# A change to a kernel

A Trainium2 kernel in raw Bass. Each change is traced through the code before it is run; then its result is given, and at the end why.

## The inputs

From the reference program:

~~~python
kernel_name = 'mk_adaln_ffn_d1_seqx_r4_c89a0a'
_drawn_inputs = setup_inputs
def setup_inputs(seed: int=0):
    np.random.seed(seed)
    _w = jnp.asarray
    def _rec_inputs():
        import jax
        import jax.numpy as jnp
        _rk = jax.random.key(seed)
        x = 7.22e-05 + 1 * jax.random.normal(jax.random.fold_in(_rk, 1), (16, 256, 512), jnp.float32)
        _lenS = 256 - jax.random.randint(jax.random.fold_in(_rk, 7), (16,), 0, max(1, 256 // 4) + 1, jnp.int32)
        _lenS2 = 256 - jax.random.randint(jax.random.fold_in(_rk, 8), (16,), 0, max(1, 256 // 4) + 1, jnp.int32)
        cond_2048 = jax.random.bernoulli(jax.random.fold_in(_rk, 11), 0.5063, (16, 512)).astype(jnp.float32)
        return (x, cond_2048)
    x, cond_2048 = _rec_inputs()
    def _L0_cond_setup():
        import jax, jax.numpy as jnp
        import numpy as np
        NH = 8
        NEG = -1e+30
        key = jax.random.key(seed)
        k1, k2, k3, k4 = jax.random.split(key, 4)
        B, D, T = (4, 256, 512)
        x = jax.random.normal(k1, (B, D, T), dtype=jnp.float32)
        mask = jax.random.randint(k2, (B, T), 0, 2).astype(jnp.float32)
        lim = float(np.sqrt(6.0 / (D + D)))
        Wq = jax.random.uniform(k3, (D, D), dtype=jnp.float32, minval=-lim, maxval=lim)
        Wo = jax.random.uniform(k4, (D, D), dtype=jnp.float32, minval=-lim, maxval=lim)
        return {'x': x, 'mask': mask, 'Wq': Wq, 'Wo': Wo}
    _L0_cond_all = _L0_cond_setup()
    _L0_cond_in = {k: v for k, v in _L0_cond_all.items() if k in ('Wq', 'Wo')}
    del _L0_cond_all
    def _L0_ffn_setup():
        import jax, jax.numpy as jnp
        import numpy as np
        B, S, D, I, E, K = (4, 256, 512, 256, 8, 2)
        key = jax.random.key(seed)
        ks = jax.random.split(key, 7)
        def w(k, shape, fan_in):
            return jax.random.normal(k, shape, dtype=jnp.float32) * fan_in ** (-0.5)
        return {'hidden_states': jax.random.normal(ks[0], (B, S, D), dtype=jnp.float32), 'router_w': w(ks[1], (D, E), D), 'gate_up_w': w(ks[2], (E, D, 2 * I), D), 'down_w': w(ks[3], (E, I, D), I), 'shared_gate_w': w(ks[4], (D, I), D), 'shared_up_w': w(ks[5], (D, I), D), 'shared_down_w': w(ks[6], (I, D), I)}
    _L0_ffn_all = _L0_ffn_setup()
    _L0_ffn_in = {k: v for k, v in _L0_ffn_all.items() if k in ('router_w', 'gate_up_w', 'down_w', 'shared_gate_w', 'shared_up_w', 'shared_down_w')}
    del _L0_ffn_all
    return {'x': x, 'cond_2048': cond_2048, 'L0_cond_Wq': _L0_cond_in['Wq'], 'L0_cond_Wo': _L0_cond_in['Wo'], 'L0_ffn_router_w': _L0_ffn_in['router_w'], 'L0_ffn_gate_up_w': _L0_ffn_in['gate_up_w'], 'L0_ffn_down_w': _L0_ffn_in['down_w'], 'L0_ffn_shared_gate_w': _L0_ffn_in['shared_gate_w'], 'L0_ffn_shared_up_w': _L0_ffn_in['shared_up_w'], 'L0_ffn_shared_down_w': _L0_ffn_in['shared_down_w']}
def setup_inputs(seed=0):
    import zlib
    import numpy as np
    out = dict(_drawn_inputs(seed))
    spreads = {}
    factors = {}
    for name, (base, spread) in spreads.items():
        noise = np.random.default_rng([zlib.crc32(name.encode()), seed]).standard_normal(out[name].shape)
        drawn = base * np.exp(spread * noise) if base else spread * noise
        out[name] = jnp.asarray(drawn.astype(out[name].dtype))
    for name, factor in factors.items():
        out[name] = (out[name] * factor).astype(out[name].dtype)
    return out
~~~

## The kernel

This version passes the check below. Parts that the changes do not touch are left out, as marked.

~~~python
from contextlib import ExitStack
import numpy as np
import concourse.bass as bass
from concourse import mybir
ALU = mybir.AluOpType
ACT = mybir.ActivationFunctionType
AX = mybir.AxisListType
F32 = mybir.dt.float32
F32R = mybir.dt.float32r
I32 = mybir.dt.int32
P = 128
BANK = 512
DK = 32
# ... lines 14 to 24 stand in the diff
    return [m for m in MISC
            if not (kind == FIRST and m[0].startswith("prev"))
            and not (kind == PENULT and m[0] == "proj0")
            and not (kind == LAST and m[0] in ("proj0", "proj1", "v0", "max0"))]
def in_bank(uses, name):
    return [m[0] for m in uses if m[-1] == BANK_OF[name]]
def misc_count(b, kind, name):
    before = len(in_bank(MISC_SETUP, name))
    if kind != FIRST:
        middles = b - 2 if kind == LAST else b - 1
        before = before + len(in_bank(misc_list(FIRST), name)) + len(in_bank(misc_list(MIDDLE), name)) * middles
    if kind == LAST:
        before = before + len(in_bank(misc_list(PENULT), name))
    return before + in_bank(misc_list(kind), name).index(name)
def setup_count(name):
    return in_bank(MISC_SETUP, name).index(name)
# ... lines 41 to 44 left out
def build(nc, x, cond, wq, wo, router_w, gate_up_w, down_w, sh_gate_w, sh_up_w, sh_down_w, out):
    B, D, T = x.shape
    E, _, F2 = gate_up_w.shape
    I = F2 // 2
    KD = D // P
    KT = T // P
    NQ = T // P
    G = D // P
    TOKENS = B * D
    TT = TOKENS // P
# ... lines 55 to 57 left out
    with ctx:
        def sb(name, shape, dt=F32):
            return ctx.enter_context(nc.sbuf_tensor(name, shape, dt))
        def sem(name):
            return ctx.enter_context(nc.semaphore(name))
        bank = [ctx.enter_context(nc.psum_tensor(f"bank{i}", [P, BANK], F32)) for i in range(8)]
# ... lines 64 to 68 left out
        shared_loaded = sem("shared_loaded")
        attention = ExitStack()
        ctx.enter_context(attention)
        def sb(name, shape, dt=F32):
            return attention.enter_context(nc.sbuf_tensor(name, shape, dt))
        HPU = 4
        NJ = HPU * NQ
# ... lines 76 to 78 left out
        R_MASK, R_MAX = 3 * DK, 3 * DK + 1
        K_LOGIT, K_ALL = 3 * DK, R_MAX + 2
        STACK_LOADS, MASK_LOADS, MAX_LOADS, SPLIT_STORES = 16 * 6, 16 * 2, 16 * 2, 16 * 2
        ADDS = 6
        logit_bank, key_bank, ctx_bank, misc = bank[0:2], bank[2:4], bank[4:6], bank[6:8]
        w_nat = sb("w_nat", [P, 2, KD, D])
# ... lines 85 to 94 stand in the diff
        qm = sb("qm", [P, T])
        q_hi = [sb(f"q_hi{g}", [P, T], F32R) for g in range(G)]
        q_lo = [sb(f"q_lo{g}", [P, T], F32R) for g in range(G)]
        q_stack = [[sb(f"q_stack{par}_{g}", [P, HPU, T], F32R) for g in range(G)] for par in range(2)]
        k_stack = [[sb(f"k_stack{par}_{g}", [P, HPU, T], F32R) for g in range(G)] for par in range(2)]
# ... lines 100 to 104 left out
        probsT = sb("probsT", [P, NJ, T])
        key_sum = [sb(f"key_sum{g}", [P, HPU, T]) for g in range(G)]
        sums_turned = sb("sums_turned", [P, T // DK, DK])
        inv_sum = sb("inv_sum", [P, T // DK])
        inv_wide = sb("inv_wide", [P, T])
# ... lines 110 to 122 stand in the diff
        max_loaded = [[sem(f"max_loaded{par}_{g}") for g in range(G)] for par in range(2)]
        ident_cleared = sem("ident_cleared")
        ident_ready = sem("ident_ready")
        ones_ready = sem("ones_ready")
        written = [sem(f"misc_written{i}") for i in range(2)]
        emptied = [sem(f"misc_emptied{i}") for i in range(2)]
        qm_ready = sem("qm_ready")
        hi_ready = sem("hi_ready")
        lo_ready = sem("lo_ready")
        logits_written = sem("logits_written")
        logits_reduced = sem("logits_reduced")
        max_hi_ready = sem("max_hi_ready")
        keys_written = sem("keys_written")
        probs_ready = sem("probs_ready")
        weighed = sem("weighed")
        added = sem("added")
        inv_chain = sem("inv_chain")
        normalised = sem("normalised")
        hidden_stored = sem("hidden_stored")
        pool_waits_passed = sem("pool_waits_passed")
        sp_waits_passed = sem("sp_waits_passed")
# ... lines 144 to 152 left out
        def is_int(n, m):
            return isinstance(n, int) and n == m
        def exists(kind, g, du):
            return not (kind == PENULT and g + du > 3) and not (kind == LAST and g + du > 1)
        def place(b, par, g, du):
            db, gg = divmod(g + du, G)
            return b + db, (par + db) % 2, gg
        def nth(b, par, each):
            return (b - par) // 2 * each + each if isinstance(b, int) else each // 2 * b + (each - each // 2 * par)
        def tail(name):
# ... lines 163 to 179 stand in the diff
                    b2, par2, _ = place(b, par, g, -2)
                    sp.wait_ge(stack_loaded[par2][g], nth(b2, par2, STACK_LOADS))
                    passed()
                ready, src, dst = ((hi_ready, q_hi, hi_dram), (lo_ready, q_lo, lo_dram))[part]
                sp.wait_ge(ready, u + 1)
                passed()
                sp.dma_start(dst[g, :, :, :].rearrange("h d t -> (h d) t"), src[g][:, :].bitcast(F32))\
                    .then_inc(split_stored, 16)
            def load_stacks(b, par, g):
                u = 2 * b + g
                if not (isinstance(u, int) and u < 4):
                    sp.wait_ge(keys_written, NJ * (u - 3))
# ... lines 192 to 202 stand in the diff
                                 mask_dram[i, bass.ds(b, 1), :].unsqueeze(1).broadcast_to([1, HPU, T]))\
                        .then_inc(mask_row_loaded[par][g], 16)
            def load_max(par, g, name, count):
                sp.wait_ge(emptied[BANK_OF[name]], count + 1)
                passed()
                for i, part in enumerate((max_hi, max_lo)):
                    dst = q_stack[par][g][R_MAX + i:R_MAX + i + 1, :, :]
# ... lines 210 to 236 stand in the diff
            load_mask_row(0, 0, 1)
            store_split(1, 1, 0, 0)
            store_split(1, 1, 0, 1)
            load_max(0, 0, "first_max0", setup_count("first_max0"))
            for dst, src in zip(shared_in, (sh_gate_w, sh_up_w)):
                sp.dma_start(dst[:, :, :], src.rearrange("(k p) i -> p k i", p=P)).then_inc(shared_loaded, 16)
# ... lines 243 to 263 stand in the diff
            def passed():
                pool.sem_inc(pool_waits_passed, 1)
            nc.gpsimd.memset(ident[:, :], 0.0).then_inc(ident_cleared, 1)
            pool.wait_ge(ident_cleared, 1)
            nc.gpsimd.affine_select(out=ident[:, :], in_=ident[:, :], compare_op=ALU.not_equal, fill=1.0,
                                    base=0, pattern=[[-1, P]], channel_multiplier=1).then_inc(ident_ready, 1)
            pool.wait_ge(mask_loaded, 16)
            nc.gpsimd.tensor_scalar(mask_k[:, :], mask_rows[:, :], MASK_NEG, -MASK_NEG, ALU.mult, ALU.add)\
                .then_inc(mask_split, 1)
            def lower(b, g):
# ... lines 274 to 280 stand in the diff
                    .then_inc(lo_ready, 1)
            def add_probs(b, g, k, pair):
                u = 2 * b + g
                pool.wait_ge(probs_ready, NJ * u + HPU * k + 2 * pair + 2)
# ... lines 285 to 288 left out
                if k == 1:
                    if not (isinstance(u, int) and u < 2):
                        pool.wait_ge(normalised, u - 1)
# ... lines 292 to 295 left out
                    passed()
                    nc.gpsimd.tensor_tensor(total, total, probs(k), ALU.add).then_inc(added, 1)
            for u in range(3):
                lower(*divmod(u, G))
# ... lines 300 to 306 stand in the diff
                            add_probs(b, g, k, pair)
            rows(pool, body)
        @block.tensor
# ... lines 310 to 374 stand in the diff
                        j = (route, [done("prev_hidT0"), done("prev_hidT1")])
                    elif name.startswith("prev_hidT"):
# ... lines 377 to 387 stand in the diff
                nc.tensor.matmul(logit_bank[i % 2][:, :], q_stack[par][g][0:K_LOGIT, h, q * P:(q + 1) * P],
                                 k_stack[par][g][0:K_LOGIT, h, :], start=True, stop=True).then_inc(logits_written, 1)
            def find_keys(b, par, g, j):
                n = NJ * (2 * b + g) + j
                k, h = divmod(j, HPU)
                if j == 0:
                    pe.wait_ge(mask_row_loaded[par][g], nth(b, par, MASK_LOADS))
                    pe.wait_ge(max_loaded[par][g], nth(b, par, MAX_LOADS))
                if not (isinstance(n, int) and n < 2):
                    pe.wait_ge(probs_ready, n - 1)
                nc.tensor.matmul(key_bank[j % 2][:, :], k_stack[par][g][0:K_ALL, h, k * P:(k + 1) * P],
                                 q_stack[par][g][0:K_ALL, h, :], start=True, stop=True).then_inc(keys_written, 1)
            def weigh(b, g, k):
                u = 2 * b + g
                pe.wait_ge(probs_ready, NJ * u + HPU * (k + 1))
                if k == 0 and not (isinstance(u, int) and u < 2):
                    pe.wait_ge(normalised, u - 1)
                for h in range(HPU):
                    last = nc.tensor.matmul(ctx_bank[g][h * DK:(h + 1) * DK, :], vals[g][:, k, h, :],
                                            probsT[:, HPU * k + h, :], start=(k == 0), stop=(k == NQ - 1))
                last.then_inc(weighed, 1)
# ... lines 409 to 419 stand in the diff
            pe.wait_ge(ones_ready, 5)
            for i in range(LEAD):
                find_logits(0, 0, 1, i)
            pe.wait_ge(router_loaded, 16)
            def body(b, kind, par):
                for s in range(2 * NJ):
                    g, j = divmod(s, NJ)
                    du, i = divmod(j + LEAD, NJ)
# ... lines 428 to 434 stand in the diff
                        elif g == 1:
                            weigh(b, 0, NQ - 1)
                        elif kind != FIRST:
                            weigh(b - 1, 1, NQ - 1)
# ... lines 439 to 447 left out
        def _(act):
            def empty(name, count, dst, view=lambda m: m[:, :]):
                i = BANK_OF[name]
                act.wait_ge(written[i], count + 1)
                nc.scalar.activation(dst, view(misc[i]), ACT.Copy).then_inc(emptied[i], 1)
            def upper(b, g, name, count):
# ... lines 454 to 460 stand in the diff
                i = BANK_OF[name]
                act.wait_ge(written[i], count + 1)
                if not is_int(2 * b + g, 0):
                    b1, par1, g1 = place(b, par, g, -1)
                    act.wait_ge(max_loaded[par1][g1], nth(b1, par1, MAX_LOADS))
                nc.scalar.activation(max_hi[:, :], misc[i][0:NJ, 0:P], ACT.Copy, scale=-1.0).then_inc(max_hi_ready, 1)
            def empty_values(b, g, name, count):
                u = 2 * b + g
                if not (isinstance(u, int) and u < 2):
                    act.wait_ge(weighed, NQ * (u - 1))
                empty(name, count, vals[g][:, :, :, :], lambda m: m[:, :].rearrange("p (k h d) -> p k h d", k=NQ, h=HPU))
            def exp(b, g, j):
                u = 2 * b + g
                k, h = divmod(j, HPU)
                act.wait_ge(keys_written, NJ * u + j + 1)
                if not is_int(u, 0):
                    if h == 0:
                        act.wait_ge(weighed, NQ * (u - 1) + k + 1)
                    if h % 2 == 0:
                        act.wait_ge(added, ADDS * (u - 1) + 2 * max(k - 1, 0) + h // 2 + 1)
# ... lines 481 to 487 stand in the diff
                        upper(b + 1, 1, name, c)
                    elif name == "proj0":
                        upper(b + 2, 0, name, c)
                    elif name == "v1":
# ... lines 492 to 500 left out
                    elif name.startswith("prev_hid"):
                        act.wait_ge(hidden_stored, 16 * b)
                        empty(name, c, hid[:, int(name[-1]), :])
            def weights(name, dst):
                empty(name, setup_count(name), dst, lambda m: m[:, :].rearrange("p (k c) -> p k c", k=KD))
            weights("wqT", wqT[:, :, :])
            upper(0, 0, "p0", setup_count("p0"))
# ... lines 508 to 513 stand in the diff
                for s in range(2 * NJ):
                    g, j = divmod(s, NJ)
                    exp(b, g, j)
                    empty_misc(b, kind, par, s)
            rows(act, body)
            act.wait_ge(hidden_stored, 16 * B)
# ... lines 520 to 524 left out
        def _(dve):
# ... lines 526 to 529 left out
                    .then_inc(logits_reduced, 1)
            def lower_max(b, g, name, count):
                i = BANK_OF[name]
                dve.wait_ge(max_hi_ready, 2 * b + g + 1)
# ... lines 534 to 547 stand in the diff
                nc.vector.transpose(sums_turned[:, :, :].rearrange("p c r -> p (c r)"), misc[i][:, :])\
                    .then_inc(emptied[i], 1)
            def invert(name, count, u):
                dve.wait_ge(emptied[BANK_OF[name]], count + 1)
                nc.vector.reciprocal(inv_sum[:, :], sums_turned[:, :, 0]).then_inc(inv_chain, 1)
                dve.wait_ge(inv_chain, 2 * u + 1)
                nc.vector.transpose(inv_wide[:, :], inv_sum[:, :].unsqueeze(2).broadcast_to([P, T // DK, DK]))\
                    .then_inc(inv_chain, 1)
            def normalise(b, g):
                u = 2 * b + g
# ... lines 558 to 585 stand in the diff
                                          misc[i][:, 0:KD * E].rearrange("p (k e) -> p k e", k=KD)).then_inc(emptied[i], 1)
            nc.vector.memset(ones_col[:, :], 1.0).then_inc(ones_ready, 1)
# ... lines 588 to 596 stand in the diff
            for i in range(LEAD):
                reduce(0, 1, i)
            def body(b, kind, par):
                for s in range(2 * NJ):
                    g, j = divmod(s, NJ)
                    du, i = divmod(j + LEAD, NJ)
# ... lines 603 to 609 stand in the diff
            dve.wait_ge(written[BANK_OF["prev_hid1"]], misc_count(B - 1, LAST, "prev_hid1") + 1)
            normalise(B - 1, 1)
            i = BANK_OF["tail_router"]
            dve.wait_ge(written[i], tail("tail_router") + 1)
            nc.vector.tensor_copy(logits_all[:, (B - 1) * KD:B * KD, :],
                                  misc[i][:, 0:KD * E].rearrange("p (k e) -> p k e", k=KD)).then_inc(emptied[i], 1)
        attention.close()
        NT = -(-(2 * TOKENS + E * (P - 1)) // (2 * P)) * 2
        KI = I // P
        def sb(name, shape, dt=F32):
            return ctx.enter_context(nc.sbuf_tensor(name, shape, dt))
        gate_up_sb = sb("gate_up_sb", [P, E * KT, F2])
        down_sb = sb("down_sb", [P, E * KI, T])
        experts_loaded = sem("experts_loaded")
        shared_in_hi, shared_in_lo = ([sb(f"shared_in_{part}{i}", [P, KT, I], F32R) for i in range(2)]
                                      for part in ("hi", "lo"))
        shared_out_hi, shared_out_lo = (sb(f"shared_out_{part}", [P, KI, T], F32R) for part in ("hi", "lo"))
# ... lines 627 to 635 left out
        with routing:
            def rb(name, shape, dt=F32):
                return routing.enter_context(nc.sbuf_tensor(name, shape, dt))
            GROUP = 8
# ... lines 640 to 658 left out
            slots = rb("slots", [P, TT, E])
# ... lines 660 to 693 left out
            def _(sp):
# ... lines 695 to 700 left out
            def _(pool):
# ... lines 702 to 717 left out
                for q in range(2 * TT // GROUP):
# ... lines 719 to 721 left out
                    for k, what in (0, token_no[:, t:t + GROUP]), (2, prob_lo[:, c, t:t + GROUP]):
                        last = nc.gpsimd.tensor_tensor(at_tile[q % 2][:, :, k, :], tile_hot[q % 2][:, :, :],
                                                       what.unsqueeze(2).broadcast_to(wide), ALU.mult)
                    last.then_inc(pool_parts_ready, 1)
            @block2.scalar
            def _(act):
                act.wait_ge(shared_loaded, 48)
                for hi, _, w in shared_parts:
                    nc.scalar.activation(hi[:, :, :], w[:, :, :], ACT.Copy).then_inc(shared_hi_ready, 1)
# ... lines 731 to 733 left out
            def _(pe):
# ... lines 735 to 739 left out
                for q in range(2 * TT // GROUP):
                    pe.wait_ge(tiles_ready, q + 1)
                    pe.wait_ge(pool_parts_ready, q + 1)
                    for k in range(GROUP):
                        n = q * GROUP + k
                        last = nc.tensor.matmul(bank[2][:, 0:3 * NT], at_place[q % 2][:, k, :],
# ... lines 746 to 749 left out
            def _(dve):
# ... lines 751 to 758 left out
                src = logits_all
                for c in range(2):
# ... lines 761 to 768 left out
                    if c == 0:
                        link(v.scalar_tensor_tensor(out=rest[:, :, :], in0=chosen[0][:, :, :], scalar=LOWEST,
                                                    in1=logits_all[:, :, :], op0=ALU.mult, op1=ALU.add))
                        src = rest
# ... lines 773 to 779 left out
                src, step, i = totals, 1, 0
                while step < TT:
                    v.tensor_copy(cum[i][:, 0:step, :], src[:, 0:step, :])
                    link(v.tensor_tensor(cum[i][:, step:TT, :], src[:, step:TT, :], src[:, 0:TT - step, :], ALU.add))
                    src, step, i = cum[i], 2 * step, 1 - i
# ... lines 785 to 814 left out
                for q in range(2 * TT // GROUP):
# ... lines 816 to 825 left out
                    hi = prob_hi[:, c, t:t + GROUP].bitcast(F32).unsqueeze(2).broadcast_to(wide)
# ... lines 827 to 839 left out
        with experts:
# ... lines 841 to 878 left out
            def exists(n):
                return not isinstance(n, int) or 0 <= n < NT
            @block3.gpsimd
            def _(pool):
# ... lines 883 to 896 left out
            def _(dve):
# ... lines 898 to 926 left out
            def _(act):
# ... lines 928 to 953 left out
            def _(sp):
# ... lines 955 to 966 left out
            def _(pe):
# ... lines 968 to 970 left out
                def turn_in(n, i):
# ... lines 972 to 974 left out
                    for k in range(KT):
                        last = nc.tensor.transpose(inT_bank[i][:, k * P:(k + 1) * P],
                                                   rows_scaled[i][:, k * P:(k + 1) * P], ident[:, :])
                    last.then_inc(in_turned, 1)
                def gate_up(n, i, e):
# ... lines 980 to 982 left out
                    for k in range(KT):
# ... lines 984 to 986 left out
                        last = nc.tensor.matmul(gu_bank[i][:, :], rows_T[i][:, k, :], w,
                                                start=(k == 0), stop=(k == KT - 1))
                    last.then_inc(gu_done, 1)
                def turn_h(n, i):
# ... lines 991 to 993 left out
                    for k in range(KI):
                        last = nc.tensor.transpose(hT_bank[i][:, k * P:(k + 1) * P],
                                                   act_h[i][:, k * P:(k + 1) * P], ident[:, :])
                    last.then_inc(h_turned, 1)
                def down(n, i, e):
# ... lines 999 to 1001 left out
                    for k in range(KI):
                        w = down_sb[:, bass.ds(e * KI + k, 1), :].rearrange("p o f -> p (o f)")
                        last = nc.tensor.matmul(out_bank[i][:, :], act_hT[i][:, k, :], w,
# ... lines 1005 to 1019 left out
        with shared:
# ... lines 1021 to 1066 left out
            def _(sp):
# ... lines 1068 to 1072 left out
                def load_x(b, i):
                    if not first_rows(b):
                        sp.wait_ge(x_added, 2 * (b - 1))
                        sp.sem_inc(sp_waits_passed, 1)
                    sp.dma_start(x_in[i][:, :, :], x[bass.ds(b, 1)].rearrange("o (k p) t -> p (o k) t", p=P))\
                        .then_inc(x_in_loaded[i], 16)
# ... lines 1079 to 1095 left out
            def _(act):
# ... lines 1097 to 1125 left out
            def _(pe):
                def products(dst, pairs):
                    for n, (a, b) in enumerate(pairs):
                        last = nc.tensor.matmul(dst, a, b, start=(n == 0), stop=(n == len(pairs) - 1))
                    return last
                def turn_tokens(b, i):
                    pe.wait_ge(tok_loaded[i], 8 * (b - i) + 16)
                    for h in range(2):
                        if not first_rows(b, 1):
                            pe.wait_ge(tokT_lo_ready, 2 * b - 1 + h)
                        for k in range(2):
                            for m in range(KD):
                                c = k * D + m * P
                                last = nc.tensor.transpose(bank[h][:, c:c + P],
                                                           tok[i][:, m, (2 * h + k) * P:(2 * h + k + 1) * P], ident[:, :])
                        last.then_inc(tok_turned, 1)
                def gate_up(b, i):
# ... lines 1143 to 1145 left out
                    for hi, lo, dst in zip(shared_in_hi, shared_in_lo, (gate_bank[i], up_bank[i])):
                        for m in range(KI):
                            last = products(dst[:, m * D:(m + 1) * D],
# ... lines 1149 to 1212 left out
                def add_up(b, i):
                    for h in range(KD):
                        rows = [expert_row[c][i][h] for c in range(2)]
                        dve.wait_ge(row_gathered[i][h], 16 * (b - i) + 32)
                        nc.vector.tensor_tensor(rows[0][:, :], rows[0][:, :], rows[1][:, :],
                                                ALU.add).then_inc(row_sum_ready, 1)
                    dve.wait_ge(x_in_loaded[i], 8 * (b - i) + 16)
                    for h in range(KD):
                        rows = [expert_row[c][i][h] for c in range(2)]
                        dve.wait_ge(row_sum_ready, 2 * b + h + 1)
                        nc.vector.tensor_tensor(rows[0][:, :], rows[0][:, :], x_in[i][:, h, :], ALU.add)\
                            .then_inc(x_added, 1)
                    for h in range(KD):
                        rows = [expert_row[c][i][h] for c in range(2)]
                        n = 2 * b + h
                        dve.wait_ge(x_added, n + 1)
                        dve.wait_ge(shared_done, n + 1)
                        if not first_rows(b, 1):
                            dve.wait_ge(out_stored[h], 16 * b)
                        nc.vector.tensor_tensor(total[h][:, :], sum_bank[h][:, :], rows[0][:, :], ALU.add)\
                            .then_inc(total_ready, 1)
# ... lines 1234 to 1246 left out
def kernel(**inputs):
# ... lines 1248 to 1251 left out
    arrays, args = {}, []
    for name in _INS:
        a = np.ascontiguousarray(inputs[name])
        arrays[f"in_{name}"] = a
        args.append(nc.dram_tensor(f"in_{name}", a.shape, mybir.dt.from_np(a.dtype), kind="ExternalInput").ap())
    shape = inputs["x"].shape
    args.append(nc.dram_tensor("out_0", shape, F32, kind="ExternalOutput").ap())
# ... lines 1259 to 1261 left out
~~~

## The check

Each version is built for the chip and then run in the instruction-level simulator with its race detector on. The run must end, and the outputs must be finite and agree with the reference within bounds. A version can fail by a data race, a semaphore race, a deadlock, NaN or inf, wrong values, a read of memory that it has not written, or a refusal by the build. The simulator fills memory that was never written with NaN and refuses most reads of bytes that still belong to an earlier tile.

## Change 1, to the kernel above

~~~diff
--- before.py
+++ after.py
@@ -14,11 +14,14 @@
 NEG = -1e30
 LOWEST = -3.0e38
 FIRST, MIDDLE, PENULT, LAST = range(4)
-MISC = [("v1", 7, 0), ("prev_sums1", 9, 1), ("proj1", 10, 0), ("max1", 11, 1), ("prev_hid0", 14, 0),
-        ("prev_hid1", 16, 1), ("prev_hidT0", 19, 0), ("prev_hidT1", 21, 1), ("v0", 23, 0), ("sums0", 25, 1),
-        ("proj0", 26, 0), ("max0", 27, 1), ("prev_router", 30, 0)]
+MISC = [("v1", (2, 3), 0), ("proj1", (4, 7), 1), ("prev_sums1", (9,), 0), ("prev_hid0", (10, 14), 1),
+        ("max1", (11,), 0),
+        ("prev_hid1", (16, 18), 0), ("v0", (19,), 1), ("proj0", (20, 22), 1), ("prev_hidT0", (23,), 0),
+        ("sums0", (25,), 0), ("prev_hidT1", (26,), 1), ("max0", (27,), 0), ("prev_router", (28, 30, 31), 0)]
+MASKED_AT = {"proj1": 8, "proj0": 23}
+EMPTIED_AT = {"proj1": 8, "proj0": 24}
 MISC_SETUP = [("wqT", 0), ("p0", 1), ("p1", 0), ("first_v0", 1), ("woT", 0), ("p2", 1), ("first_max0", 0)]
-MISC_TAIL = [("tail_sums1", 1), ("tail_hid0", 0), ("tail_hid1", 1), ("tail_hidT0", 0), ("tail_hidT1", 1),
+MISC_TAIL = [("tail_sums1", 0), ("tail_hid0", 1), ("tail_hid1", 0), ("tail_hidT0", 0), ("tail_hidT1", 1),
              ("tail_router", 0)]
 BANK_OF = dict([(m[0], m[-1]) for m in MISC + MISC_SETUP + MISC_TAIL])
 def misc_list(kind):
@@ -85,10 +88,10 @@
         wqT = sb("wqT", [P, KD, D])
         woT = sb("woT", [P, KD, D])
         router_sb = sb("router_sb", [P, KT, E])
-        x_row = sb("x_row", [P, KD, T])
+        x_row = [sb(f"x_row{par}", [P, KD, T]) for par in range(2)]
         mask_rows = sb("mask_rows", [B, T])
         mask_k = sb("mask_k", [B, T])
-        mask_wide = sb("mask_wide", [P, T])
+        mask_wide = [sb(f"mask_wide{par}", [P, T]) for par in range(2)]
         mask_dram = nc.dram_tensor("mask_dram", [2, B, T], F32)
         hi_dram, lo_dram = (nc.dram_tensor(f"{part}_dram", [G, HPU, DK, T], F32) for part in ("hi", "lo"))
         qt = [sb(f"qt{g}", [P, T]) for g in range(G)]
@@ -110,13 +113,14 @@
         ctxn = sb("ctxn", [P, G, T])
         hid = sb("hid", [P, KD, T])
         hidT = sb("hidT", [P, KD, KT, P])
-        x_loaded = sem("x_loaded")
+        x_loaded = [sem(f"x_loaded{par}") for par in range(2)]
         weights_loaded = [sem(f"weights_loaded{i}") for i in range(2)]
         router_loaded = sem("router_loaded")
         mask_loaded = sem("mask_loaded")
         mask_split = sem("mask_split")
         mask_stored = sem("mask_stored")
-        wide_loaded = sem("wide_loaded")
+        wide_loaded = [sem(f"wide_loaded{par}") for par in range(2)]
+        head_loaded = [sem(f"head_loaded{h}") for h in range(HPU)]
         split_stored = sem("split_stored")
         stack_loaded = [[sem(f"stack_loaded{par}_{g}") for g in range(G)] for par in range(2)]
         mask_row_loaded = [[sem(f"mask_row_loaded{par}_{g}") for g in range(G)] for par in range(2)]
@@ -163,17 +167,32 @@
             return tail_count(B, name)
         def four(m):
             return m[:, :].rearrange("p (k c) -> p k c", c=P)
+        def fill_stacks(eng, par, g):
+            hi, lo = (part[g, :, :, :].rearrange("h d t -> d h t") for part in (hi_dram, lo_dram))
+            for stack, parts in ((k_stack[par][g], (hi, hi, lo)), (q_stack[par][g], (hi, lo, hi))):
+                for r, part in enumerate(parts):
+                    eng.dma_start(stack[r * DK:(r + 1) * DK, :, :].bitcast(F32), part)\
+                        .then_inc(stack_loaded[par][g], 16)
         @block.sync
         def _(sp):
             def passed():
                 sp.sem_inc(sp_waits_passed, 1)
-            def load_x(b):
-                if not is_int(b, 0):
-                    sp.wait_ge(qm_ready, 2 * b)
+            def load_x(b, par):
+                if not (isinstance(b, int) and b < 2):
+                    sp.wait_ge(qm_ready, 2 * b - 2)
                     passed()
-                sp.dma_start(x_row[:, :, :], x[bass.ds(b, 1)].rearrange("o (k p) t -> p (o k) t", p=P))\
-                    .then_inc(x_loaded, 16)
-                sp.dma_start(mask_wide[:, :], cond[bass.ds(b, 1), :].broadcast_to([P, T])).then_inc(wide_loaded, 16)
+                sp.dma_start(x_row[par][:, :, :], x[bass.ds(b, 1)].rearrange("o (k p) t -> p (o k) t", p=P))\
+                    .then_inc(x_loaded[par], 16)
+                sp.dma_start(mask_wide[par][:, :], cond[bass.ds(b, 1), :].broadcast_to([P, T]))\
+                    .then_inc(wide_loaded[par], 16)
+            def load_heads(g):
+                sp.wait_ge(lo_ready, 1)
+                for h in range(HPU):
+                    for stack, parts in ((k_stack[0][g], (q_hi[g], q_hi[g], q_lo[g])),
+                                         (q_stack[0][g], (q_hi[g], q_lo[g], q_hi[g]))):
+                        for r, part in enumerate(parts):
+                            sp.dma_start(stack[r * DK:(r + 1) * DK, h, :].bitcast(F32),
+                                         part[h * DK:(h + 1) * DK, :].bitcast(F32)).then_inc(head_loaded[h], 16)
             def store_split(b, par, g, part):
                 u = 2 * b + g
                 if part == 0 and not (isinstance(u, int) and u < 2):
@@ -192,11 +211,7 @@
                     passed()
                 sp.wait_ge(split_stored, SPLIT_STORES * (u + 1))
                 passed()
-                hi, lo = hi_dram[g, :, :, :].rearrange("h d t -> d h t"), lo_dram[g, :, :, :].rearrange("h d t -> d h t")
-                for stack, parts in ((k_stack[par][g], (hi, hi, lo)), (q_stack[par][g], (hi, lo, hi))):
-                    for r, part in enumerate(parts):
-                        sp.dma_start(stack[r * DK:(r + 1) * DK, :, :].bitcast(F32), part)\
-                            .then_inc(stack_loaded[par][g], 16)
+                fill_stacks(sp, par, g)
             def load_mask_row(b, par, g):
                 for i, stack in enumerate((q_stack[par][g], k_stack[par][g])):
                     sp.dma_start(stack[R_MASK:R_MASK + 1, :, :].bitcast(F32),
@@ -210,27 +225,24 @@
                     sp.dma_start(dst.bitcast(F32).rearrange("o h (q p) -> o (h q) p", p=P), part[:, :].bitcast(F32))\
                         .then_inc(max_loaded[par][g], 16)
             def store_hidden(b, copied):
-                for i in range(2):
-                    sp.wait_ge(emptied[i], copied[i])
+                for name, count in copied:
+                    sp.wait_ge(emptied[BANK_OF[name]], count + 1)
                     passed()
                 sp.dma_start(hidden[bass.ds(b * D, D), :].rearrange("(k p) t -> p k t", p=P), hid[:, :, :])\
                     .then_inc(hidden_stored, 16)
             sp.sem_inc(hidden_stored, 16)
+            sp.sem_inc(split_stored, SPLIT_STORES)
+            sp.sem_inc(stack_loaded[0][0], STACK_LOADS)
             sp.dma_start(w_nat[:, 0, :, :], wq.rearrange("(m p) d -> p m d", p=P)).then_inc(weights_loaded[0], 16)
-            load_x(0)
+            load_x(0, 0)
             sp.dma_start(mask_rows[:, :], cond).then_inc(mask_loaded, 16)
+            load_x(1, 1)
             sp.dma_start(w_nat[:, 1, :, :], wo.rearrange("(m p) d -> p m d", p=P)).then_inc(weights_loaded[1], 16)
             sp.dma_start(router_sb[:, :, :], router_w.rearrange("(k p) e -> p k e", p=P)).then_inc(router_loaded, 16)
-            store_split(0, 0, 0, 0)
-            store_split(0, 0, 0, 1)
-            load_stacks(0, 0, 0)
-            load_x(1)
-            store_split(0, 0, 1, 0)
-            store_split(0, 0, 1, 1)
-            load_stacks(0, 0, 1)
             sp.wait_ge(mask_split, 1)
             for i, part in enumerate((mask_rows, mask_k)):
                 sp.dma_start(mask_dram[i, :, :], part[:, :]).then_inc(mask_stored, 16)
+            load_heads(0)
             sp.wait_ge(ones_ready, 5)
             sp.wait_ge(mask_stored, 32)
             load_mask_row(0, 0, 0)
@@ -243,21 +255,22 @@
             sp.dma_start(shared_out[:, :, :], sh_down_w.rearrange("(k p) d -> p k d", p=P)).then_inc(shared_loaded, 16)
             def body(b, kind, par):
                 for g in range(G):
-                    if g == 1 and exists(kind, 1, 3):
-                        load_x(b + 2)
+                    if g == 0 and exists(kind, 1, 3):
+                        load_x(b + 2, par)
                     if exists(kind, g, 2):
                         load_stacks(*place(b, par, g, 2))
                         load_mask_row(*place(b, par, g, 2))
                     if g == 1 and kind != FIRST:
-                        store_hidden(b - 1, [misc_count(b, kind, f"prev_hid{i}") + 1 for i in range(2)])
+                        store_hidden(b - 1, [(name, misc_count(b, kind, name)) for name in ("prev_hid0", "prev_hid1")])
+                    if exists(kind, g, 3):
+                        store_split(*place(b, par, g, 3), 0)
                     if exists(kind, g, 1):
                         name = f"max{1 - g}"
                         load_max(*place(b, par, g, 1)[1:], name, misc_count(b, kind, name))
                     if exists(kind, g, 3):
-                        store_split(*place(b, par, g, 3), 0)
                         store_split(*place(b, par, g, 3), 1)
             rows(sp, body)
-            store_hidden(B - 1, [tail(f"tail_hid{i}") + 1 for i in range(2)])
+            store_hidden(B - 1, [(name, tail(name)) for name in ("tail_hid0", "tail_hid1")])
             sp.wait_ge(hidden_stored, 16 * B + 16)
         @block.gpsimd
         def _(pool):
@@ -274,7 +287,10 @@
                 u = 2 * b + g
                 pool.wait_ge(hi_ready, u + 1)
                 passed()
-                if not (isinstance(u, int) and u < 2):
+                if is_int(u, 2):
+                    for loaded in head_loaded:
+                        pool.wait_ge(loaded, STACK_LOADS)
+                elif not (isinstance(u, int) and u < 2):
                     pool.wait_ge(split_stored, SPLIT_STORES * (u - 1))
                     passed()
                 nc.gpsimd.tensor_tensor(q_lo[g][:, :], qm[:, :], q_hi[g][:, :].bitcast(F32), ALU.subtract)\
@@ -300,7 +316,7 @@
             def body(b, kind, par):
                 for g in range(G):
                     for k in range(1, NQ):
-                        if k == NQ - 1 and exists(kind, g, 3):
+                        if k == 2 and exists(kind, g, 3):
                             b3, _, g3 = place(b, par, g, 3)
                             lower(b3, g3)
                         for pair in range(2):
@@ -310,65 +326,75 @@
         def _(pe):
             def turn(dst, src, n=P):
                 return nc.tensor.transpose(dst, src, ident[0:n, 0:n])
-            def turn_blocks(dst, src, n):
-                for k in range(n):
+            def turn_blocks(dst, src, ks):
+                for k in ks:
                     last = turn(dst[:, k * P:(k + 1) * P], src(k))
                 return last
-            def turn_weights(m, i):
+            def share(n, part, parts):
+                return range(part * n // parts, (part + 1) * n // parts)
+            def turn_weights(m, part, parts, i):
                 pe.wait_ge(weights_loaded[i], 16)
                 for k in range(KD):
                     for j in range(KD):
                         c = k * D + j * P
                         last = turn(m[:, c:c + P], w_nat[:, i, j, k * P:(k + 1) * P])
                 return last
-            def project_q(m, b, g):
-                pe.wait_ge(x_loaded, 16 * (b + 1))
-                for k in range(KD):
-                    last = nc.tensor.matmul(m[:, :], wqT[:, k, g * P:(g + 1) * P], x_row[:, k, :],
+            def project_q(m, part, parts, b, par, g):
+                if part == 0:
+                    pe.wait_ge(x_loaded[par], nth(b, par, 16))
+                for k in share(KD, part, parts):
+                    last = nc.tensor.matmul(m[:, :], wqT[:, k, g * P:(g + 1) * P], x_row[par][:, k, :],
                                             start=(k == 0), stop=(k == KD - 1))
                 return last
-            def turn_values(m, b, g):
-                pe.wait_ge(hi_ready, 2 * b + g + 1)
-                return turn_blocks(m, lambda k: qt[g][:, k * P:(k + 1) * P], NQ)
-            def turn_max(m, b, g):
+            def turn_values(m, part, parts, b, g):
+                if part == 0:
+                    pe.wait_ge(hi_ready, 2 * b + g + 1)
+                return turn_blocks(m, lambda k: qt[g][:, k * P:(k + 1) * P], share(NQ, part, parts))
+            def turn_max(m, part, parts, b, g):
                 pe.wait_ge(logits_reduced, NJ * (2 * b + g + 1))
                 return turn(m[0:NJ, 0:P], row_max[g][:, :])
-            def add_up(m, b, g):
+            def add_up(m, part, parts, b, g):
                 pe.wait_ge(added, ADDS * (2 * b + g + 1))
                 for h in range(HPU):
                     last = nc.tensor.matmul(m[h * DK:(h + 1) * DK, :], ones_col[:, :], key_sum[g][:, h, :],
                                             start=True, stop=True)
                 return last
-            def hidden_half(m, b, e):
-                pe.wait_ge(normalised, 2 * b + 2)
-                for g in range(G):
+            def hidden_half(m, part, parts, b, e):
+                for g in share(G, part, parts):
+                    pe.wait_ge(normalised, 2 * b + g + 1)
                     last = nc.tensor.matmul(m[:, :], woT[:, g, e * P:(e + 1) * P], ctxn[:, g, :],
                                             start=(g == 0), stop=(g == G - 1))
                 return last
-            def turn_hidden(m, e, copied):
-                pe.wait_ge(emptied[BANK_OF[f"prev_hid{e}"]], copied)
-                return turn_blocks(m, lambda k: hid[:, e, k * P:(k + 1) * P], KT)
-            def route(m, copied):
-                for e in range(KD):
-                    pe.wait_ge(emptied[BANK_OF[f"prev_hidT{e}"]], copied[e])
-                    for k in range(KT):
-                        last = nc.tensor.matmul(m[:, e * E:(e + 1) * E], hidT[:, e, k, :], router_sb[:, k, :],
-                                                start=(k == 0), stop=(k == KT - 1))
+            def turn_hidden(m, part, parts, e, copied):
+                if part == 0:
+                    pe.wait_ge(emptied[BANK_OF[f"prev_hid{e}"]], copied)
+                return turn_blocks(m, lambda k: hid[:, e, k * P:(k + 1) * P], share(KT, part, parts))
+            def route(m, part, parts, copied):
+                for n in share(KD * KT, part, parts):
+                    e, k = divmod(n, KT)
+                    if k == 0:
+                        pe.wait_ge(emptied[BANK_OF[f"prev_hidT{e}"]], copied[e])
+                    last = nc.tensor.matmul(m[:, e * E:(e + 1) * E], hidT[:, e, k, :], router_sb[:, k, :],
+                                            start=(k == 0), stop=(k == KT - 1))
                 return last
+            def use_part(name, count, part, parts, f, *args):
+                i = BANK_OF[name]
+                if part == 0 and not is_int(count, 0):
+                    pe.wait_ge(emptied[i], count)
+                last = f(misc[i], part, parts, *args)
+                if part == parts - 1:
+                    last.then_inc(written[i], 1)
             def use(name, count, f, *args):
-                i = BANK_OF[name]
-                if not is_int(count, 0):
-                    pe.wait_ge(emptied[i], count)
-                f(misc[i], *args).then_inc(written[i], 1)
-            def use_misc(b, kind, slot):
+                use_part(name, count, 0, 1, f, *args)
+            def use_misc(b, kind, par, slot):
                 done = lambda n: misc_count(b, kind, n) + 1
-                for name, s, _ in misc_list(kind):
-                    if s != slot:
+                for name, slots, _ in misc_list(kind):
+                    if slot not in slots:
                         continue
                     job = {
                         "v1": (turn_values, b, 1), "v0": (turn_values, b + 1, 0),
                         "prev_sums1": (add_up, b - 1, 1), "sums0": (add_up, b, 0),
-                        "proj1": (project_q, b + 1, 1), "proj0": (project_q, b + 2, 0),
+                        "proj1": (project_q, b + 1, 1 - par, 1), "proj0": (project_q, b + 2, par, 0),
                         "max1": (turn_max, b, 1), "max0": (turn_max, b + 1, 0),
                         "prev_hid0": (hidden_half, b - 1, 0), "prev_hid1": (hidden_half, b - 1, 1)}
                     if name == "prev_router":
@@ -377,11 +403,14 @@
                         j = (turn_hidden, int(name[-1]), done(f"prev_hid{name[-1]}"))
                     else:
                         j = job[name]
-                    use(name, misc_count(b, kind, name), *j)
+                    use_part(name, misc_count(b, kind, name), slots.index(slot), len(slots), *j)
             def find_logits(b, par, g, i):
                 n = NJ * (2 * b + g) + i
                 h, q = divmod(i, NQ)
-                if i == 0:
+                if isinstance(n, int) and n < NJ:
+                    if q == 0:
+                        pe.wait_ge(head_loaded[h], STACK_LOADS)
+                elif i == 0:
                     pe.wait_ge(stack_loaded[par][g], nth(b, par, STACK_LOADS))
                 if not (isinstance(n, int) and n < 2):
                     pe.wait_ge(logits_reduced, n - 1)
@@ -409,11 +438,11 @@
             pe.wait_ge(ident_ready, 1)
             use("wqT", setup_count("wqT"), turn_weights, 0)
             pe.wait_ge(emptied[BANK_OF["wqT"]], setup_count("wqT") + 1)
-            use("p0", setup_count("p0"), project_q, 0, 0)
-            use("p1", setup_count("p1"), project_q, 0, 1)
+            use("p0", setup_count("p0"), project_q, 0, 0, 0)
+            use("p1", setup_count("p1"), project_q, 0, 0, 1)
             use("first_v0", setup_count("first_v0"), turn_values, 0, 0)
             use("woT", setup_count("woT"), turn_weights, 1)
-            use("p2", setup_count("p2"), project_q, 1, 0)
+            use("p2", setup_count("p2"), project_q, 1, 1, 0)
             for i in range(NJ):
                 find_logits(0, 0, 0, i)
             use("first_max0", setup_count("first_max0"), turn_max, 0, 0)
@@ -428,7 +457,7 @@
                     if exists(kind, g, du + 1):
                         find_logits(*place(b, par, g, du + 1), i)
                     find_keys(b, par, g, j)
-                    use_misc(b, kind, s)
+                    use_misc(b, kind, par, s)
                     if j % HPU == 1:
                         if j > HPU:
                             weigh(b, g, j // HPU - 1)
@@ -454,7 +483,10 @@
                 u = 2 * b + g
                 act.wait_ge(qm_ready, u + 1)
                 empty(name, count, qt[g][:, :])
-                if not (isinstance(u, int) and u < 2):
+                if is_int(u, 2):
+                    for loaded in head_loaded:
+                        act.wait_ge(loaded, STACK_LOADS)
+                elif not (isinstance(u, int) and u < 2):
                     act.wait_ge(split_stored, SPLIT_STORES * (u - 1))
                 nc.scalar.activation(q_hi[g][:, :], qm[:, :], ACT.Copy).then_inc(hi_ready, 1)
             def upper_max(b, par, g, name, count):
@@ -481,7 +513,7 @@
                 nc.scalar.activation(probsT[:, j, :], key_bank[j % 2][:, :], ACT.Exp, scale=SCALE).then_inc(probs_ready, 1)
             def empty_misc(b, kind, par, slot):
                 for name, s, _ in misc_list(kind):
-                    if s + (2 if name.startswith("proj") else 0) != slot:
+                    if EMPTIED_AT.get(name, s[-1]) != slot:
                         continue
                     c = misc_count(b, kind, name)
                     if name == "proj1":
@@ -508,6 +540,11 @@
             upper(0, 1, "p1", setup_count("p1"))
             empty_values(0, 0, "first_v0", setup_count("first_v0"))
             weights("woT", woT[:, :, :])
+            for ready, src, dst in ((hi_ready, q_hi[1], hi_dram), (lo_ready, q_lo[1], lo_dram)):
+                act.wait_ge(ready, 2)
+                act.dma_start(dst[1, :, :, :].rearrange("h d t -> (h d) t"), src[:, :].bitcast(F32)).then_inc(split_stored, 16)
+            act.wait_ge(split_stored, 2 * SPLIT_STORES)
+            fill_stacks(act, 0, 1)
             upper(1, 0, "p2", setup_count("p2"))
             upper_max(0, 0, 0, "first_max0", setup_count("first_max0"))
             def body(b, kind, par):
@@ -534,14 +571,14 @@
                 nc.vector.scalar_tensor_tensor(out=max_lo[:, :], in0=misc[i][0:NJ, 0:P], scalar=-1.0,
                                                in1=max_hi[:, :].bitcast(F32), op0=ALU.mult, op1=ALU.subtract)\
                     .then_inc(emptied[i], 1)
-            def mask_q(b, g, name, count):
+            def mask_q(b, par, g, name, count):
                 u = 2 * b + g
                 i = BANK_OF[name]
-                dve.wait_ge(wide_loaded, 16 * (b + 1))
+                dve.wait_ge(wide_loaded[par], nth(b, par, 16))
                 if not is_int(u, 0):
                     dve.wait_ge(lo_ready, u)
                 dve.wait_ge(written[i], count + 1)
-                nc.vector.tensor_tensor(qm[:, :], misc[i][:, :], mask_wide[:, :], ALU.mult).then_inc(qm_ready, 1)
+                nc.vector.tensor_tensor(qm[:, :], misc[i][:, :], mask_wide[par][:, :], ALU.mult).then_inc(qm_ready, 1)
             def turn_sums(name, count):
                 i = BANK_OF[name]
                 dve.wait_ge(written[i], count + 1)
@@ -558,28 +595,28 @@
                 dve.wait_ge(inv_chain, 2 * u + 2)
                 dve.wait_ge(weighed, NQ * (u + 1))
                 nc.vector.tensor_tensor(ctxn[:, g, :], ctx_bank[g][:, :], inv_wide[:, :], ALU.mult).then_inc(normalised, 1)
-            def do_misc(b, kind, slot):
+            def do_misc(b, kind, par, slot):
                 g, j = divmod(slot, NJ)
                 names = [m[0] for m in misc_list(kind)]
                 proj, maxi = f"proj{1 - g}", f"max{1 - g}"
                 sums, bs, gs = ("prev_sums1", b - 1, 1) if g == 0 else ("sums0", b, 0)
+                if proj in names and slot == MASKED_AT[proj]:
+                    b3, par3, g3 = place(b, par, g, 3)
+                    mask_q(b3, par3, g3, proj, misc_count(b, kind, proj))
                 if sums in names:
                     c = misc_count(b, kind, sums)
                     if j == 9:
                         turn_sums(sums, c)
                     if j == 10:
                         invert(sums, c, 2 * bs + gs)
-                if j == 10 and proj in names:
-                    b3, _, g3 = place(b, 0, g, 3)
-                    mask_q(b3, g3, proj, misc_count(b, kind, proj))
                 if j == 11 and maxi in names:
                     b1, _, g1 = place(b, 0, g, 1)
                     lower_max(b1, g1, maxi, misc_count(b, kind, maxi))
-                if j == 11 and sums in names:
+                if j == 12 and sums in names:
                     if g == 1 and kind != FIRST:
                         dve.wait_ge(written[BANK_OF["prev_hid1"]], misc_count(b, kind, "prev_hid1") + 1)
                     normalise(bs, gs)
-                if slot == 30 and kind != FIRST:
+                if slot == 31 and kind != FIRST:
                     i, c = BANK_OF["prev_router"], misc_count(b, kind, "prev_router")
                     dve.wait_ge(written[i], c + 1)
                     nc.vector.tensor_copy(logits_all[:, bass.ds((b - 1) * KD, KD), :],
@@ -588,9 +625,9 @@
             for stacks in k_stack:
                 for stack in stacks:
                     nc.vector.memset(stack[R_MASK:P, :, :].bitcast(F32), 1.0).then_inc(ones_ready, 1)
-            mask_q(0, 0, "p0", setup_count("p0"))
-            mask_q(0, 1, "p1", setup_count("p1"))
-            mask_q(1, 0, "p2", setup_count("p2"))
+            mask_q(0, 0, 0, "p0", setup_count("p0"))
+            mask_q(0, 0, 1, "p1", setup_count("p1"))
+            mask_q(1, 1, 0, "p2", setup_count("p2"))
             for i in range(NJ):
                 reduce(0, 0, i)
             lower_max(0, 0, "first_max0", setup_count("first_max0"))
@@ -603,7 +640,7 @@
                     if exists(kind, g, du + 1):
                         bb, _, gg = place(b, par, g, du + 1)
                         reduce(bb, gg, i)
-                    do_misc(b, kind, s)
+                    do_misc(b, kind, par, s)
             rows(dve, body)
             turn_sums("tail_sums1", tail("tail_sums1"))
             invert("tail_sums1", tail("tail_sums1"), UNITS - 1)
~~~

### Trace

1. The hunks in order.
   - `MISC` entries become slot tuples with new banks, `MASKED_AT` and `EMPTIED_AT` appear, and the tail banks change.
   - `x_row`, `mask_wide`, `x_loaded` and `wide_loaded` are doubled. Four `head_loaded` semaphores are added.
   - `fill_stacks` is factored out, and `load_x` takes a parity.
   - `load_heads` fills unit 0's stacks straight from SBUF.
   - `store_hidden` takes names. SP adds `sem_inc` on `split_stored` and `stack_loaded[0][0]`.
   - The SP body is reordered. Pool's `lower` gains a `u == 2` case and moves to `k == 2`.
   - PE jobs run in parts, and `find_logits` waits per head for unit 0.
   - ACT's `upper` gains the same case, and ACT stores and loads unit 1.
   - DVE gets `mask_q` parities, with `normalise` at j=12 and the router copy at slot 31.

2. Do the tuples keep each bank's order? Bank 0 in issue order: v1 (2,3), prev_sums1 9, max1 11, prev_hid1 (16,18), prev_hidT0 23, sums0 25, max0 27, prev_router (28,30,31). Bank 1: proj1 (4,7), prev_hid0 (10,14), v0 19, proj0 (20,22), prev_hidT1 26. That is list order in each bank, so `misc_count` gives the true index. No two part ranges of one bank overlap, so no foreign `start=True` lands inside an open group. The Trainium skill's PSUM page says such a start would clear the bank's written bits; here none does.

3. Are parts complete? `share(2, p, 2)` gives {0}, {1}. `share(4, p, 2)` gives 0–1, 2–3. The router's `share(8, p, 3)` gives 0–1, 2–4, 5–7. Its n=4 has k=0, so the start for e=1 falls in slot 30, after e=0 finished at n=3, and the hidT1 wait sits there. `written` rises only on the last part, and matmuls complete in program order by the TensorE page. A single-part `use` covers the whole range.

4. Consumers, per slot. ACT empties at `s[-1]`, or 8 and 24 for proj. Bank 1 on ACT runs 8, 14, 19, 24, 26, matching the PE. DVE masks proj1 at 8 after PE slot 7, and proj0 at 23 after slot 22. ACT's `upper` waits `qm_ready`, so the two never read the bank together. For max, DVE waits `max_hi_ready`. Each next PE use waits `emptied`, which forbids a bank conflict.

5. Can slots deadlock? PE slot 20 needs v0 emptied by ACT slot 19. That waits `weighed >= 4*(2b+1)`, given by `weigh(b, 0, 3)` at slot 17. v1 at ACT slot 3 needs the weigh issued at slot 1. PE slot 14 needs `normalised >= 2b`, from DVE slot 12, whose logits PE slot 12 already issued. Hid part 0 at slot 10 needs only 2b-1, from the former body's slot 28. Every wait points to an earlier slot.

6. Does `normalise(b, 0)` at slot 28 overwrite `ctxn[:, 0]` early? It waits for prev_hid1's `written`, made at slot 18, and prev_hid0 is earlier on the PE. That closes it. `ctxn[:, 1]` at slot 12 follows the previous body's same wait.

7. Is `qt` overwritten before `turn_values`? `qt[1]` is rewritten at ACT slot 8, after ACT emptied v1 at slot 3, which waited for the transposes. `qt[0]` is rewritten at 24, after 19. Closed.

8. `load_x(b + 2, par)` waits `qm_ready >= 2b+2`, so units 0..2b+1 are masked. Batch b's last reader, unit 2b+1, is among them, for both `x_row[par]` and `mask_wide[par]`. At b=0 setup gives 3 and 2 is needed. Counts: `nth(0,0,16)=16`, `nth(1,1,16)=16`, `nth(2,0,16)=32`; the register form gives 8·2+16=32. proj1 passes `1 - par` with b+1, and proj0 `par` with b+2. DVE gets both through `place`.

9. Unit 0's stacks. `load_heads` waits `lo_ready >= 1`, which follows `hi_ready`. Per head it issues six DMAs, 96 = `STACK_LOADS`. PE waits `head_loaded[h]` at q=0, i = 0, 4, 8, 12. `find_keys` of unit 0 follows all four on the PE. ACT's `upper(1, 0)` and Pool's `lower` for u=2 wait for all four before overwriting `q_hi[0]` and `q_lo[0]`. The DMA page asks for the full count; 96 is the whole total.

10. Can the pre-paid counts satisfy a wait wrongly? `split_stored` starts at 32. ACT's two stores bring 64, and ACT waits 64 before loading unit 1. Could SP's unit 2 store supply it? It waits `hi_ready >= 3`, which is ACT's `upper(1, 0)`, after that wait. So no. Pool and ACT for u=3 wait 64, reached only when unit 1's stores landed. `load_stacks` for u=2 waits 96, and unit 3's stores follow it on SP.
   `stack_loaded[0][0]` at 96 serves only unit 2's store, whose DRAM half had no reader. Unit 4 then needs 192, and its loads follow.

11. Unit 1's path: ACT's q_hi[1] and q_lo[1] stores wait 2 on hi and lo. `fill_stacks(act, 0, 1)` adds 96 to `stack_loaded[0][1]`, as PE and unit 3's `store_split` expect. ACT may issue these DMAs by the DMA page. Setup has no circle: Pool lowers units 0 and 1 without heads, SP loads heads after `lo_ready` 1, then ACT proceeds to p2.

12. SP body. Storing hi before `load_max` waits ACT slot 8 or 24, both before max at 11 or 27. Part 1 waits `lo_ready`; Pool lowers at k=2 after hi, and `mask_q` at slot 23 needs unit 2b+3 lowered in g=0. `load_stacks` for 2b+3 in g=1 finds its stores issued in g=0. `store_hidden` waits bank 1 for hid0 and bank 0 for hid1, by name.

13. Tail: `BANK_OF` agrees between every `prev_` and `tail_` name (sums 0, hid 1/0, hidT 0/1, router 0), as `turn_hidden` and `route` require. The tail calls and part of ACT's emptying are left out.
   Space grows by 6 KiB; a full total cannot be formed, but the large buffers printed are 64 KiB of stacks, 32 of `probsT` and 16 of `key_sum`, far below 208 KiB. Six more semaphores are modest against the 256 on the core, of which some are reserved.

14. Weighing: no fault appeared. The riskiest access is ACT overwriting `q_hi[0]` while head loads read it; `for loaded in head_loaded: act.wait_ge(loaded, STACK_LOADS)` closes it, and the pre-paid `split_stored` is closed by ACT's order before `upper(1, 0)`. The version is expected to pass, with residual doubt over the left-out tail lines.

Verdict before the run: it passes the check (chance of passing: 85 in 100).

### Result

The version passed the check. It also gave the right result on a Trainium2 chip.

## Why change 1 passed

A near version failed with a semaphore race:

~~~text
SemaphoreRace: PE (I-1124) waits for semaphore $111 head_loaded >= 96, which can be met by SP (I-67) (incremented it to 16), SP (I-68) (incremented it to 32), SP (I-69) (incremented it to 48), SP (I-70) (incremented it to 64), SP (I-71) (incremented it to 80), SP (I-72) (incremented it to 96) and also by SP (I-71) (incremented it to 80), SP (I-72) (incremented it to 96), SP (I-73) (incremented it to 112), SP (I-74) (incremented it to 128), SP (I-75) (incremented it to 144), SP (I-76) (incremented it to 160): on hardware the wait may pass after either.
~~~

From that version to this one (the hunks that bear on the fault; 4 others are left out):

~~~diff
--- before.py
+++ after.py
@@ -121,5 +121,5 @@
         mask_stored = sem("mask_stored")
         wide_loaded = [sem(f"wide_loaded{par}") for par in range(2)]
-        head_loaded = sem("head_loaded")
+        head_loaded = [sem(f"head_loaded{h}") for h in range(HPU)]
         split_stored = sem("split_stored")
         stack_loaded = [[sem(f"stack_loaded{par}_{g}") for g in range(G)] for par in range(2)]
@@ -193,5 +193,5 @@
                         for r, part in enumerate(parts):
                             sp.dma_start(stack[r * DK:(r + 1) * DK, h, :].bitcast(F32),
-                                         part[h * DK:(h + 1) * DK, :].bitcast(F32)).then_inc(head_loaded, 16)
+                                         part[h * DK:(h + 1) * DK, :].bitcast(F32)).then_inc(head_loaded[h], 16)
             def store_split(b, par, g, part):
                 u = 2 * b + g
@@ -289,5 +289,6 @@
                 passed()
                 if is_int(u, 2):
-                    pool.wait_ge(head_loaded, 4 * STACK_LOADS)
+                    for loaded in head_loaded:
+                        pool.wait_ge(loaded, STACK_LOADS)
                 elif not (isinstance(u, int) and u < 2):
                     pool.wait_ge(split_stored, SPLIT_STORES * (u - 1))
@@ -409,5 +410,5 @@
                 if isinstance(n, int) and n < NJ:
                     if q == 0:
-                        pe.wait_ge(head_loaded, STACK_LOADS * (h + 1))
+                        pe.wait_ge(head_loaded[h], STACK_LOADS)
                 elif i == 0:
                     pe.wait_ge(stack_loaded[par][g], nth(b, par, STACK_LOADS))
@@ -484,5 +485,6 @@
                 empty(name, count, qt[g][:, :])
                 if is_int(u, 2):
-                    act.wait_ge(head_loaded, 4 * STACK_LOADS)
+                    for loaded in head_loaded:
+                        act.wait_ge(loaded, STACK_LOADS)
                 elif not (isinstance(u, int) and u < 2):
                     act.wait_ge(split_stored, SPLIT_STORES * (u - 1))
~~~

The easiest place to break is the early start of unit 0. `load_heads(0)` issues 24 DMAs back to back, six per head, and `find_logits` reads head `h` before later heads need have landed. Each head now has its own counter: `.then_inc(head_loaded[h], 16)` against `pe.wait_ge(head_loaded[h], STACK_LOADS)`. Six increments of 16 make 96, the whole total of that semaphore, so passing means exactly those six landed.

The near version put all 24 on one `head_loaded` and waited `STACK_LOADS * (h + 1)`. The message says the wait for 96 can be met by I-67 to I-72 or by I-71 to I-76. By issue order these are head 0's six, or likely its last two with four of head 1, so the matmul could read head 0's rows before they land. The DMA page states the rule: DMAs in flight together have no fixed completion order, so a shared semaphore's partial count does not tell which landed.

The waits before `q_hi[0]` and `q_lo[0]` are overwritten changed only in form. The old `4 * STACK_LOADS` was 384, the full total of 24 DMAs; now ACT and Pool wait for 96 on each of four semaphores. The chip run was also right.

The trace in hindsight. The forecast was right. Step 9 decided it: six DMAs per head, 96 as the whole total of each `head_loaded[h]`, and waits at i = 0, 4, 8 and 12. It did not spell out that a partial count of a shared semaphore would be ambiguous, which the near version's message shows. The last sentence of step 5 is too wide: some waits point to the same slot, as DVE's `turn_sums` at slot 9 waits for the sums that the PE writes at slot 9, and `exp` waits for the keys of its own slot; its conclusion stands. Step 13 rested partly on the left-out tail and part of ACT's emptying, and formed no full space total. The result settles that the build found room, that the new slots and left-out tail lines do not deadlock, and that the pre-paid counts of step 10 raise no reported race.

To carry over. When a change lets a consumer start after some of a batch of DMAs, check that every increment that a partial wait does not count is ordered after the wait or after the increments that it counts; waiting for the full total of a semaphore that only those DMAs increment is enough. Issue order on one queue does not make a partial count of a shared semaphore identify them.
